# A change to a kernel

A Trainium2 kernel in raw Bass. Each change is traced through the code before it is run; then its result is given, and at the end why.

## The inputs

The reference program's inputs, by name, type and shape:

~~~text
x: float32 [16, 128, 1024]
ctx_4096: float32 [16, 128, 1024]
g_xattn: float32 [2]
g_ffn: float32 [2]
L0_xattn_Wq: float32 [1024, 1024]
L0_xattn_bq: float32 [1024]
L0_xattn_Wk: float32 [1024, 1024]
L0_xattn_bk: float32 [1024]
L0_xattn_Wv: float32 [1024, 1024]
L0_xattn_bv: float32 [1024]
L0_xattn_interference: float32 [16, 4, 4]
L0_xattn_amp: float32 [1]
L0_xattn_Wo: float32 [1024, 1024]
L0_xattn_bo: float32 [1024]
L0_ffn_W: float32 [1024, 1024]
L0_ffn_bias: float32 [1024]
L0_ffn_A: float32 [16, 16, 1024]
L0_ffn_Bf: float32 [16, 1024, 16]
L0_ffn_coeffs: float32 [16]
L0_ffn_scales: float32 [16]
L1_xattn_Wq: float32 [128, 128]
L1_xattn_bq: float32 [128]
L1_xattn_Wk: float32 [128, 128]
L1_xattn_bk: float32 [128]
L1_xattn_Wv: float32 [128, 128]
L1_xattn_bv: float32 [128]
L1_xattn_Wo: float32 [128, 128]
L1_xattn_bo: float32 [128]
L1_ffn_weight: float32 [1024, 1024]
L1_ffn_bias: float32 [1024]
L1_ffn_centroids: float32 [64, 1024]
L1_ffn_assignments: int32 [1024]
~~~

## The kernel

This version passes the check below. Parts that the changes do not touch are left out, as marked.

~~~python
from contextlib import ExitStack
import numpy as np
import concourse.bass as bass
from concourse import mybir
F32 = mybir.dt.float32
F32R = mybir.dt.float32r
BF16 = mybir.dt.bfloat16
I32 = mybir.dt.int32
ALU = mybir.AluOpType
ACT = mybir.ActivationFunctionType
X = mybir.AxisListType.X
P = 128
B = 16
D = 1024
NC = D // P
TOK = B * P
M = 4
HD = 16
HP = 32
UH = 8
NU = D // (UH * HD)
WIN, PADL = 16, 8
TSTEP = P - WIN
NT1 = 9
NCL = 64
QS = 0.25
RAW = 4
START = 32
def done(t):
    return t + START + 1
def free(t, depth=2):
    return t + START + 1 - depth
def t_range(i):
    if i == 0:
        return 0, PADL + TSTEP, 0
    t0 = PADL + TSTEP * i
    return t0, TSTEP if i < NT1 - 1 else D - t0, t0 - PADL
# ... lines 38 to 49 left out
def scope(nc, ctx):
    def sb(name, shape, dt=F32):
        return ctx.enter_context(nc.sbuf_tensor(name, shape, dt))
    def ps(name, shape, dt=F32):
        return ctx.enter_context(nc.psum_tensor(name, shape, dt))
    def sem(name):
        ctx.sems.append(nc.alloc_semaphore(name=name))
        return ctx.sems[-1]
    return sb, ps, sem
def begin(eng, *sems):
    for s in sems:
        eng.sem_inc(s, START)
def one_ahead(eng, turns, first, second, started=False):
# ... lines 63 to 73 left out
        sb, ps, sem = scope(nc, ctx)
# ... lines 75 to 83 left out
        unit = sb("unit", [P, D])
# ... lines 85 to 138 left out
    def __init__(self, nc, ctx, e, name, src, scale=1.0, share=None, raw=None):
        sb, ps, sem = scope(nc, ctx)
        self.e, self.src, self.scale = e, src, scale
# ... lines 142 to 173 left out
        at = (slice(None), slice(4 * h, 4 * h + 4), bass.ts(RAW * i + k, P))
# ... lines 175 to 199 left out
        sb, ps, sem = scope(nc, ctx)
        self.src, self.lowrank, self.raw, self.a, self.bt = src, lowrank, raw, a, bt
# ... lines 202 to 212 left out
        for dst, src in ((self.ce[:, 0, :], co), (self.ce[:, 1, :], sc),
                         (self.bt, bt.rearrange("(k p) n -> p k n", p=P)),
                         (self.a, a.rearrange("(k p) n -> p k n", p=P))):
# ... lines 216 to 263 left out
        sb, ps, sem = scope(nc, ctx)
        self.rows = src.rearrange("(o p) c -> o p c", p=P)
# ... lines 266 to 297 left out
        sb, ps, sem = scope(nc, ctx)
# ... lines 299 to 330 left out
    G = B // 2
    with Stage(nc) as ctx:
        sb, ps, sem = scope(nc, ctx)
# ... lines 334 to 338 left out
        tb = ps("q_tb", [P, 4, 512]); qb = ps("q_qb", [P, 4, 512])
        x_in = [sem(f"q_x_in{k}") for k in range(4)]
        normed = sem("q_normed"); turned = sem("q_turned"); xhi = sem("q_xhi"); xlo = sem("q_xlo")
# ... lines 342 to 435 left out
    G = B // 2
    with Stage(nc) as ctx:
        sb, ps, sem = scope(nc, ctx)
# ... lines 439 to 538 left out
def staggered(eng, units, per_loop, stages, between=None, at=0, started=()):
    top = max(lead for lead, _ in stages)
    assert top <= per_loop
    def step(i, s, last):
        for lead, f in stages:
            place = s + lead
            if place < 0 or (last and place >= per_loop) or (s < 0 and f in started):
                continue
            turn = i + 1 if place >= per_loop else i
            f(per_loop * turn + place % per_loop, place % per_loop, turn)
    for s in range(-top, 0):
        if between and s == at:
            between()
        step(0, s, False)
    if between and at == 0:
        between()
    turns = units // per_loop
    with eng.Fori(0, turns - 1) as i:
        for s in range(per_loop):
            step(i, s, False)
    for s in range(per_loop):
        step(turns - 1, s, True)
class Units:
    def __init__(self, layer):
        self.layer = layer
        self.per_batch = NU if layer == 0 else NT1
        self.group = 4 if layer == 0 else 3
        self.per_loop = 16 if layer == 0 else 36
        self.batches = self.per_loop // self.per_batch
        self.groups = self.per_loop // self.group
        self.ahead = self.group + 4
    def rows(self, s):
        return P if self.layer == 0 else t_range(s % NT1)[1]
    def group_rows(self, s):
        first = s - s % self.group
        return max(self.rows(first + j) for j in range(self.group))
    def first(self, s):
        return s % self.per_batch == 0
    def group_first(self, s):
        return s % self.group == 0
    def group_last(self, s):
        return s % self.group == self.group - 1
    def nth_group(self, s, i):
# ... lines 582 to 589 stand in the diff
    G, L, upb = un.group, un.ahead, un.per_batch
    R = UH * G
    E = layer
    D3 = 2 + E
    with Stage(nc) as ctx:
        sb, ps, sem = scope(nc, ctx)
        if layer == 0:
            pairs, length, shifts = 16, P, 1
        else:
            pairs, length, shifts = 4, D, G
# ... lines 600 to 633 stand in the diff
        block = ctx.enter_context(nc.Block())
        def twice(a):
            return a.rearrange("r p x -> (r p) x").unsqueeze(1).to_broadcast([64, 2, a.shape[2]])
        def by_head(bank):
            return bank.rearrange("p b (h x) -> p (b h) x", h=4)
        def place(s):
            if layer == 0:
                return s // 4, slice(4 * (s % 4), 4 * (s % 4) + 4), slice(0, P), slice(0, P)
            t0, m, w0 = t_range(s % NT1)
            return s // NT1, slice(0, 4), slice(t0, t0 + m), slice(w0, w0 + P)
        @block.sync
# ... lines 645 to 652 stand in the diff
                    return
                slot, b = s // 4, un.batches * i + s // NU
                sp.wait_ge(st_done, done(u - 13))
                part = slice(s // 4 % 2 * pairs * P, (s // 4 % 2 + 1) * pairs * P)
                sp.dma_start(qs[:, slot].rearrange("p s t -> p (s t)").bitcast(F32),
                             twice(e.q0[b][:, :, part])).then_inc(qk_in[slot], 16)
                sp.dma_start(ks[:, slot].rearrange("p s t -> p (s t)").bitcast(F32),
                             e.k0[b][:, :, part].rearrange("r j x -> (r j) x")).then_inc(qk_in[slot], 16)
            def load_batch(u, s, i):
                if s % NT1:
                    return
                slot, b = s // NT1, un.batches * i + s // NT1
                sp.wait_ge(st_done, done(u - 28))
                sp.dma_start(qs[:, slot].rearrange("p s t -> p (s t)").bitcast(F32),
                             twice(e.q1[b])).then_inc(qk_in[slot], 16)
                sp.dma_start(ks[:, slot].rearrange("p s t -> p (s t)").bitcast(F32),
                             e.k1[b].rearrange("r j x -> (r j) x")).then_inc(qk_in[slot], 16)
            def load_values(u, s, i):
                if s % upb:
                    return
                slot, b = s // upb % 2, un.batches * i + s // upb
                sp.wait_ge(v_ready, free(b))
                flat = vraw[:, slot]
                if layer == 0:
                    sp.dma_start(flat, e.v0[b]).then_inc(v_in[slot], 16)
                else:
                    rows = e.v1[b]
                    windows = bass.AP(rows.tensor, rows.offset, [[P, P], [TSTEP * P, NT1], [1, P]])
                    sp.dma_start(flat, windows).then_inc(v_in[slot], 16)
            def store(u, s, i):
                slot, b = s // upb % 2, un.batches * i + s // upb
# ... lines 684 to 704 stand in the diff
                w.start(pool)
            def values(b, s, nth):
                pool.wait_ge(v_in[s], 16 * (nth + 1))
# ... lines 708 to 722 stand in the diff
                        w.load(pool, i)
                    for s in range(2):
                        values(2 * i + s, s, i)
# ... lines 726 to 728 left out
            def batch_values(u, s, i):
                if un.first(s):
                    values(un.batches * i + s // upb, s // upb % 2, un.batches // 2 * i + s // upb // 2)
            def mask(u, s, i):
                m = un.rows(s)
                kind = {None: 1, 0: 0, 1: 2}[un.edge(s)]
                pool.wait_ge(expd, done(u))
# ... lines 736 to 742 stand in the diff
            staggered(pool, B * upb, un.per_loop, [(2, mask), (6, batch_values)])
        @block.vector
        def _(dve):
# ... lines 746 to 752 stand in the diff
                m = un.rows(s)
                dve.wait_ge(scored, done(u))
                to = nmax[0:m, s // G % 2, :].rearrange("p (a x) -> p a x", a=2)
                if layer == 0:
                    to = to[:, :, 4 * (s % 4):4 * (s % 4) + 4]
                else:
                    to = to.rearrange("p a (j t) -> p a t j", t=G)[:, :, s % G, :]
                if un.edge(s) is None:
                    dve.tensor_reduce(to, s_bank[0:m].rearrange("p b (h x) -> p b h x", h=4), X, ALU.max,
                                      negate=True).then_inc(maxed, 1)
                    return
                nth = 2 * un.batches * i + 2 * (s // NT1) + un.edge(s)
# ... lines 765 to 794 stand in the diff
                act.wait_ge(valued, free(u, D3))
                act.activation(pt[:, s % D3, :, 0:m], by_head(st_bank[:, 2 * k:2 * k + 2, :])[:, :, 0:m],
                               ACT.Exp).then_inc(expd, 1)
            def shift(u, s, i):
                if not un.group_last(s):
                    return
                g, k, mg = un.nth_group(s, i), s // G % 2, un.group_rows(s)
# ... lines 802 to 808 stand in the diff
                    return
                for tile in range(G):
# ... lines 811 to 829 stand in the diff
                if layer == 0:
                    if s % 4 == 0:
                        pe.wait_ge(qk_in[slot], 32 * (i + 1))
                elif un.first(s):
                    pe.wait_ge(qk_in[slot], 32 * (i + 1))
                pe.wait_ge(maxed, free(u, 1))
                if layer == 1:
                    kind = {None: 1, 0: 0, 1: 2}[un.edge(s)]
                    for bank in range(2):
                        pe.matmul(s_bank[0:m, bank, :], identb[:, 0:m],
                                  band[:, kind, :, :].rearrange("p h t -> p (h t)"), start=True, stop=False,
                                  skip_group_check=True)
                for j in range(4):
                    for half in range(2):
                        at = slice(64 * half, 64 * half + 64)
                        a = pe.matmul(s_bank[0:m, half, j * P:(j + 1) * P], qs[at, slot, js.start + j, q],
                                      ks[at, slot, js.start + j, k], start=layer == 0, stop=True,
                                      skip_group_check=True)
                a.then_inc(scored, 1)
            def turn_max(u, s, i):
                if not un.group_last(s):
# ... lines 851 to 858 stand in the diff
                if un.group_first(s):
                    nth = un.groups // 2 * i + s // G // 2
                    pe.wait_ge(shift_in[s // G % 2], 16 * shifts * (nth + 1))
                pe.wait_ge(expd, free(u))
                for j in range(4):
                    for half in range(2):
                        at = slice(64 * half, 64 * half + 64)
                        a = pe.matmul(st_bank[:, st + half, j * P:j * P + m], ks[at, slot, js.start + j, k],
                                      qs[at, slot, js.start + j, q], start=True, stop=True,
                                      skip_group_check=True)
# ... lines 869 to 898 stand in the diff
    with Stage(nc) as ctx:
        sb, ps, sem = scope(nc, ctx)
        if ln_on:
            ln = Norm(nc, ctx, n + "ln")
        xin = sb(n + "xin", [P, 4, D])
        rows = sb(n + "rows", [P, 4, D])
# ... lines 905 to 907 left out
        tb = ps(n + "tb", [P, 4, 512]); gb = ps(n + "gb", [P, 4, 512])
        bias_in = sem(n + "bias_in"); masked = sem(n + "masked")
        x_in = [sem(n + f"x_in{k}") for k in range(4)]
        ready = sem(n + "ready") if ln_on else None
        turned = sem(n + "turned"); xhi = sem(n + "xhi"); xlo = sem(n + "xlo"); mm = sem(n + "mm")
        based = sem(n + "based"); gated = sem(n + "gated"); summed = sem(n + "res_added")
        out_sem = [sem(n + f"out{k}") for k in range(2)]
        block = ctx.enter_context(nc.Block())
        loads = 1 if ln_on else 2
        halves = lambda a: a.rearrange("p (a b) -> p a b", a=2)
        @block.sync
        def _(sp):
            begin(sp, *out_sem)
            def load(t, s, i):
# ... lines 922 to 928 stand in the diff
                sp.dma_start(dst[t], out[:, s % 2, :]).then_inc(out_sem[s % 2], 16)
            load(0, 0, 0)
            sp.dma_start(biasb[:], bias.partition_broadcast(P)).then_inc(bias_in, 16)
# ... lines 932 to 934 left out
            for k in range(2):
                sp.wait_ge(out_sem[k], 16 * (B // 2) + START)
# ... lines 937 to 941 left out
        def _(dve):
# ... lines 943 to 946 left out
            if mask is not None:
                dve.tensor_tensor(biasb[:], biasb[:], mask, ALU.mult).then_inc(masked, 1)
            if mask is not None:
                dve.wait_ge(masked, 1)
            def normalise(t, s, i):
                k = s % 2
                dve.wait_ge(x_in[s], 16 * loads * (i + 1))
                if ln_on:
                    dve.wait_ge(turned, free(t))
                    ln.run(dve, t, k, xin[:, s, :], rows[:, k, :]).then_inc(ready, 1)
                    dve.wait_ge(ready, done(t))
                dve.scalar_tensor_tensor(xin[:, s, :], biasb[:], gate(t), xin[:, s, :],
                                         ALU.mult, ALU.add).then_inc(based, 1)
            def turned_lo(t, s, i):
# ... lines 961 to 967 stand in the diff
                k = s % 2
                dve.wait_ge(mm, done(t))
                dve.wait_ge(based, t + 1)
                dve.wait_ge(out_sem[k], 16 * (2 * i + s // 2) + START)
                if mask is None:
                    dve.scalar_tensor_tensor(halves(out[:, k, :]), gb[:, 2 * k:2 * k + 2, :], gate(t),
                                             halves(xin[:, s, :]), ALU.mult, ALU.add).then_inc(summed, 1)
                    return
                dve.scalar_tensor_tensor(halves(out[:, k, :]), gb[:, 2 * k:2 * k + 2, :], gate(t),
                                         halves(mask), ALU.mult, ALU.mult).then_inc(gated, 1)
                dve.wait_ge(gated, t + 1)
                dve.tensor_tensor(out[:, k, :], out[:, k, :], xin[:, s, :], ALU.add).then_inc(summed, 1)
            staggered(dve, B, 4, [(2, normalise), (1, turned_lo), (0, output)])
        @block.scalar
        def _(act):
# ... lines 983 to 1005 stand in the diff
                return three_passes(pe, gb[:, 2 * k + h, :], lambda x, c: xt[x][:, k, c, :],
                                    lambda y, c: (w.hi, w.lo)[y][:, c, h * 512:(h + 1) * 512], range(NC))
            def first_half(t, s, i):
                pe.wait_ge(xlo, done(t))
                pe.wait_ge(summed, free(t))
                half(t, s, 0)
# ... lines 1012 to 1021 stand in the diff
        ln1 = Norm(nc, ctx, "fln"); ln2 = Norm(nc, ctx, "pln")
        shared = sb("f0_shared", [P, 8, D])
        w = LowRankWeight(nc, ctx, "f0", e.i["WfT0"], (e.i["A0"], e.i["BfT0"], e.i["coeffs"], e.i["scales"]),
# ... lines 1025 to 1030 left out
        wt = sb("p1_wt", [P, 4, P]); b = sb("p1_b", [P, 4]); bvb = sb("p1_bvb", [P, P])
        xn = sb("p1_xn", [P, 2, D]); cin = sb("p1_cin", [P, 2, D]); vout = sb("p1_v", [P, 2, NC, P])
        banks = ps("f0_banks", [P, 8, 512])
        tb, gb, pb, vb = banks[:, 0:2, :], banks[:, 2:4, :], banks[:, 4:6, :], banks[:, 6:8, :]
        w_in = sem("p1_w_in"); scaled = sem("p1_scaled"); bias_in = sem("f0_bias_in")
        x_in = [sem(f"f0_x_in{k}") for k in range(4)]; c_in = [sem(f"p1_c_in{k}") for k in range(2)]
        ready = sem("f0_ready"); turned = sem("f0_turned"); xhi = sem("f0_xhi"); xlo = sem("f0_xlo")
        mm = sem("f0_mm"); based = sem("f0_based"); summed = sem("f0_res_added")
        normed = sem("p1_normed"); pmm = [sem("p1_qmm"), sem("p1_kmm")]; hi = [sem("p1_qhi"), sem("p1_khi")]
        lo = [sem("p1_qlo"), sem("p1_klo")]; vmm = sem("p1_vmm"); vdone = sem("p1_vdone")
        x_out = [sem(f"f0_x_out{k}") for k in range(2)]; v_out = [sem(f"p1_v_out{k}") for k in range(2)]
        qk_out = [[sem(f"p1_{c}_out{k}") for k in range(2)] for c in "qk"]
        block = ctx.enter_context(nc.Block())
        halves = lambda a: a.rearrange("p (a b) -> p a b", a=2)
# ... lines 1045 to 1168 left out
        def _(pe):
# ... lines 1170 to 1187 left out
            def project(j, other, late):
                def run(t, s, i):
# ... lines 1190 to 1194 left out
                    src = (cin if j else xn)[:, s % 2, :]
# ... lines 1196 to 1212 left out
def select(nc, e, w):
    with Stage(nc) as ctx:
        sb, ps, sem = scope(nc, ctx)
        ln = Norm(nc, ctx, "seln")
# ... lines 1217 to 1233 stand in the diff
        out_sem = [sem(f"se_out{k}") for k in range(2)]
        block = ctx.enter_context(nc.Block())
        halves = lambda a: a.rearrange("p (a b) -> p a b", a=2)
        def batches(eng, stages):
            pairs = [(lead, lambda t, place, i, f=f: f(t, place % 2, place, i)) for lead, f in stages]
            staggered(eng, B, 4, pairs)
        @block.sync
        def _(sp):
            begin(sp, *out_sem)
            for dst, src in ((wt[:], e.i["WT1"][:, 3, :]), (b[:], e.i["b1"]),
                             (cent[:], e.i["centT"].rearrange("(c p) n -> p c n", p=P)),
# ... lines 1245 to 1252 stand in the diff
                sp.wait_ge(summed, done(t))
                sp.dma_start(e.x3[t], x3[:, s, :]).then_inc(out_sem[s], 16)
            batches(sp, [(3, load), (0, store)])
            for k in range(2):
                sp.wait_ge(out_sem[k], 16 * (B // 2) + START)
# ... lines 1258 to 1267 left out
        def _(dve):
# ... lines 1269 to 1290 left out
            def choose(t, s, place, i):
                dve.wait_ge(expd, done(t))
                dve.tensor_reduce(total[:], ex[:, s, :], X, ALU.add).then_inc(small, 1)
                dve.wait_ge(small, 4 * t + 1)
                dve.reciprocal(share[:], total[:]).then_inc(small, 1)
                dve.wait_ge(small, 4 * t + 2)
                dve.tensor_scalar(hits[:], ex[:, s, :], share[:, 0:1], 0.01, ALU.mult, ALU.is_gt).then_inc(small, 1)
# ... lines 1298 to 1301 left out
                dve.tensor_scalar(e.token_gate[:, bass.ds(t, 1)], any_[:], e.gate[:, 3:4], None,
                                  ALU.mult).then_inc(chosen, 1)
            batches(dve, [(3, residual), (1, lowest), (0, choose)])
# ... lines 1305 to 1320 stand in the diff
                act.wait_ge(logit, free(t))
                act.activation(xt[:, s].rearrange("p (a c) t -> p a (c t)", a=2), xb[:], ACT.Copy).then_inc(x_out, 1)
            def exponential(t, s, place, i):
# ... lines 1324 to 1339 stand in the diff
                pe.wait_ge(x_out, free(t, 1))
                for c in range(NC):
                    m = pe.transpose(xb[:, c // 4, c % 4 * P:(c % 4 + 1) * P], xn[:, s, c * P:(c + 1) * P],
                                     e.ident[:])
                m.then_inc(x_turned, 1)
            def logits(t, s, place, i):
                pe.wait_ge(x_out, done(t))
                pe.wait_ge(expd, free(t, 1))
# ... lines 1348 to 1354 stand in the diff
            for h in range(2):
                m = pe.matmul(ob[:, h, :], sel[:], onehot[:, h * 512:(h + 1) * 512], start=True, stop=True)
            m.then_inc(fin_pe, 1)
# ... lines 1358 to 1365 left out
        e.row_mask = scope(nc, ctx)[0]("row_mask", [P, D])
# ... lines 1367 to 1369 left out
def program(nc, ins, out, stages=99):
    e = Env()
    e.i = ins
    dram = lambda name, shape, dt=F32: nc.dram_tensor(name, shape, dt).ap()
    e.q0 = dram("q0", [B, 32, 2, 32 * P]); e.k0 = dram("k0", [B, 32, 4, 32 * P])
    e.v0 = dram("v0", [B, P, D])
# ... lines 1376 to 1382 stand in the diff
        e.gate = sb("gate", [P, 4])
        e.token_gate = sb("token_gate", [P, B])
        e.out = out
        e.bqf = sb("bqf", [P, NC]); e.bkf = sb("bkf", [P, NC]); e.bvf = sb("bvf", [P, D])
# ... lines 1387 to 1389 left out
def layout(x, ctx_4096, g_xattn, g_ffn, L0_xattn_Wq, L0_xattn_bq, L0_xattn_Wk, L0_xattn_bk, L0_xattn_Wv, L0_xattn_bv,
           L0_xattn_interference, L0_xattn_amp, L0_xattn_Wo, L0_xattn_bo, L0_ffn_W, L0_ffn_bias, L0_ffn_A, L0_ffn_Bf,
           L0_ffn_coeffs, L0_ffn_scales, L1_xattn_Wq, L1_xattn_bq, L1_xattn_Wk, L1_xattn_bk, L1_xattn_Wv,
           L1_xattn_bv, L1_xattn_Wo, L1_xattn_bo, L1_ffn_weight, L1_ffn_bias, L1_ffn_centroids,
           L1_ffn_assignments):
    part, free_ = np.arange(P)[:, None], np.arange(P)[None, :]
    h, d, i = part // 64, part // 4 % 16, part % 4
# ... lines 1397 to 1422 stand in the diff
    c = np.ascontiguousarray
    f = np.float32
    return {
# ... lines 1426 to 1432 stand in the diff
        "x": x, "ctx": ctx_4096, "ctxT": c(ctx_4096.reshape(TOK, D).T),
        "Wq0": L0_xattn_Wq, "Wk0": L0_xattn_Wk, "Wv0": L0_xattn_Wv,
        "bq0": col(L0_xattn_bq), "bk0": col(L0_xattn_bk), "bv0": col(L0_xattn_bv),
        "WoT0": c(L0_xattn_Wo.T[heads0]), "bo0": L0_xattn_bo,
        "WfT0": c(L0_ffn_W.T), "bf0": L0_ffn_bias,
# ... lines 1438 to 1444 stand in the diff
    }
def kernel(**inputs):
    import concourse.bacc as bacc
# ... lines 1448 to 1456 left out
~~~

## The check

Each version is built for the chip and then run in the instruction-level simulator with its race detector on. The run must end, and the outputs must be finite and agree with the reference within bounds. A version can fail by a data race, a semaphore race, a deadlock, NaN or inf, wrong values, a read of memory that it has not written, or a refusal by the build. The simulator fills memory that was never written with NaN and refuses most reads of bytes that still belong to an earlier tile. The race detector takes semaphore waits and drains, with what follows from them, as order. Queue order serves between TensorE's matmuls and transposes, except in the row-tile case below; on another engine it does not order a compute instruction's write after an earlier compute instruction's read, whatever the distance. It also counts as data races, when nothing orders them, two engines on one PSUM bank and 32-partition quadrant, reads included; two matmuls from different row tiles of one tiling mode into one bank and quadrant; and two Pool instructions in which different Q7 cores both read or both write the same 16 partitions, the cores being counted from each operand's start partition. A wait on an engine's compute instruction covers its earlier compute instructions. Most reads of SBUF or PSUM bytes last written under another tensor's name are refused, padding included.

## Change 1, to the kernel above

~~~diff
--- before.py
+++ after.py
@@ -582,8 +582,6 @@
         return self.groups * i + s // self.group
     def edge(self, s):
         return {0: 0, NT1 - 1: 1}.get(s % NT1) if self.layer == 1 else None
-    def group_edge(self, s):
-        return {0: 0, NT1 // 3 - 1: 1}.get(s % NT1 // 3) if self.layer == 1 else None
 def attend(nc, e, layer, w=None):
     un = Units(layer)
     n = f"a{layer}_"
@@ -600,34 +598,35 @@
         qs = sb(n + "qs", [P, 4, pairs, length], F32R)
         ks = sb(n + "ks", [P, 4, pairs, length], F32R)
         vraw = sb(n + "vraw", [P, 2, upb * P])
-        vz = sb(n + "vz", [P, 2, 4 * upb, 3 * HD])
-        ones = sb(n + "ones", [P, 3 * HD])
-        nmax = sb(n + "nmax", [P, 2, R])
+        vpad = sb(n + "vpad", [P, 2, UH * upb, HP])
+        nmax = sb(n + "nmax", [P, 2, R], F32R)
         nrow = sb(n + "nrow", [R, 2, P], F32R)
         pt = sb(n + "pt", [P, D3, UH, P])
-        rinv = sb(n + "rinv", [P, 2, P])
-        att = sb(n + "att", [P, 2, D])
+        osb = sb(n + "osb", [P, 2, 2, P])
+        rinv = sb(n + "rinv", [P, 2, UH])
+        att = sb(n + "att", [P, 2, upb * P])
+        stores = 1 if layer == 0 else 3
         mark = sb(n + "mark", [P, 1])
         if layer == 1:
             bandf = sb(n + "bandf", [P, 2, 3, P])
             band = sb(n + "band", [P, 3, 4, P], BF16)
             bandi = sb(n + "bandi", [P, 3, P], I32)
             identb = sb(n + "identb", [P, P], BF16)
-            edges = sb(n + "edges", [P, 2])
+            edges = sb(n + "edges", [P, 2, 2])
             raw = sb(n + "raw", [P, UH])
-            pad_ln = sb(n + "pad_ln", [R, 2, P])
-            pad_sel = sb(n + "pad_sel", [R, 4, 2 * HD])
-            pad_in = sb(n + "pad_in", [R, 2, P])
-            pad_exp = sb(n + "pad_exp", [R, 2, P])
+            low = sb(n + "low", [P, 2, UH])
+            epad = sb(n + "epad", [P, 2, UH])
+            den = sb(n + "den", [P, UH])
         s_bank = ps(n + "s_bank", [P, 2, 512]); st_bank = ps(n + "st_bank", [P, 4, 512])
-        n_bank = ps(n + "n_bank", [P, 1, 512]); o_bank = ps(n + "o_bank", [P, 1, 512])
+        b_bank = ps(n + "b_bank", [P, 1, 512]); o_bank = ps(n + "o_bank", [P, 1, 512])
         zeroed = sem(n + "zeroed"); const = sem(n + "const")
         qk_in = [sem(n + f"qk_in{k}") for k in range(4)]
         v_in = [sem(n + f"v_in{k}") for k in range(2)]
         v_ready = sem(n + "v_ready")
         scored = sem(n + "scored"); maxed = sem(n + "maxed"); turned = sem(n + "turned"); rowed = sem(n + "rowed")
         shift_in = [sem(n + f"shift_in{k}") for k in range(2)]
-        padded = sem(n + "padded"); pad_done = sem(n + "pad_done"); padmax = sem(n + "padmax")
+        padmax = sem(n + "padmax"); lowed = sem(n + "lowed"); pad_done = sem(n + "pad_done")
+        ev_o = sem(n + "ev_o"); back = sem(n + "back")
         masked = sem(n + "masked"); st_done = sem(n + "st_done"); expd = sem(n + "expd"); valued = sem(n + "valued")
         inv = sem(n + "inv"); normed = sem(n + "normed")
         out_sem = [sem(n + f"out{k}") for k in range(2)]
@@ -645,8 +644,7 @@
         def _(sp):
             begin(sp, *out_sem)
             if layer == 1:
-                for dst, src in ((bandf[:], e.i["band"]), (edges[:], e.i["edges"]), (pad_ln[:], e.i["pad_ln"]),
-                                 (pad_sel[:], e.i["pad_sel"])):
+                for dst, src in ((bandf[:], e.i["band"]), (edges[:], e.i["edges"])):
                     sp.dma_start(dst, src).then_inc(const, 16)
             def load_half(u, s, i):
                 if s % 4:
@@ -684,21 +682,27 @@
                 if s % upb != upb - 1:
                     return
                 sp.wait_ge(normed, done(u))
-                sp.dma_start((e.att0 if layer == 0 else e.att1)[b], att[:, slot, :]).then_inc(out_sem[slot], 16)
+                if layer == 0:
+                    sp.dma_start(e.att0[b], att[:, slot, :]).then_inc(out_sem[slot], 16)
+                    return
+                for t0, m, tile, tiles in ((*t_range(0)[:2], 0, 1), (*t_range(1)[:2], 1, NT1 - 2),
+                                           (*t_range(NT1 - 1)[:2], NT1 - 1, 1)):
+                    dst = e.att1[b][t0:t0 + m * tiles, :].rearrange("(n r) o -> r n o", n=tiles)
+                    src = att[0:m, slot, tile * P:(tile + tiles) * P].rearrange("p (n o) -> p n o", n=tiles)
+                    sp.dma_start(dst, src).then_inc(out_sem[slot], 16)
             if layer == 0:
                 staggered(sp, B * upb, un.per_loop, [(0, store), (14, load_half), (10, load_values)])
             else:
                 staggered(sp, B * upb, un.per_loop, [(0, store), (18, load_batch), (14, load_values)])
             for k in range(2):
-                sp.wait_ge(out_sem[k], 16 * (B // 2) + START)
+                sp.wait_ge(out_sem[k], 16 * stores * (B // 2) + START)
         @block.gpsimd
         def _(pool):
             pool.memset(mark[:], 0.0)
-            pool.memset(nmax[:], 0.0)
-            pool.memset(ones[:], 1.0)
-            pool.memset(vz[:], 0.0).then_inc(zeroed, 1)
+            pool.memset(nmax[:].bitcast(F32), 0.0)
+            pool.memset(vpad[:], 0.0).then_inc(zeroed, 1)
             pool.wait_ge(zeroed, 1)
-            pool.memset(ones[:, HD:2 * HD], 0.0).then_inc(zeroed, 1)
+            pool.memset(vpad[:, :, :, HD:HD + 1], 1.0).then_inc(zeroed, 1)
             pool.wait_ge(zeroed, 2)
             begin(pool, v_ready)
             if w:
@@ -708,15 +712,12 @@
                 pool.wait_ge(valued, upb * (b - 1) + START)
                 pool.wait_ge(v_ready, free(b, 1))
                 pool.tensor_tensor(mark[:], mark[:], mark[:], ALU.mult)
-                for a in range(2):
-                    dst = vz[:, s, :, 2 * HD * a:2 * HD * a + HD]
-                    if layer == 0:
-                        src = vraw[:, s].rearrange("p (o a d m) -> p a m o d", a=2, d=HD, m=4)[:, a]
-                        cp = pool.tensor_copy(dst.rearrange("p (m o) d -> p m o d", m=4), src)
-                    else:
-                        src = vraw[:, s].rearrange("p (x a d) -> p a x d", a=2, d=HD)[:, a]
-                        cp = pool.tensor_copy(dst, src)
-                cp.then_inc(v_ready, 1)
+                if layer == 0:
+                    pool.tensor_copy(vpad[:, s, :, 0:HD].rearrange("p (m x) d -> p m x d", m=4),
+                                     vraw[:, s].rearrange("p (x d m) -> p m x d", d=HD, m=4)).then_inc(v_ready, 1)
+                else:
+                    pool.tensor_copy(vpad[:, s, :, 0:HD],
+                                     vraw[:, s].rearrange("p (h d) -> p h d", d=HD)).then_inc(v_ready, 1)
             if layer == 0:
                 with pool.Fori(0, B // 2) as i:
                     if w:
@@ -736,7 +737,7 @@
                 p = pt[:, s % D3, :, 0:m]
                 pool.tensor_tensor(p.bitcast(I32), p.bitcast(I32), bandi[:, kind, 0:m].unsqueeze(1).to_broadcast([P, UH, m]),
                                    ALU.mult).then_inc(masked, 1)
-            pool.wait_ge(const, 64)
+            pool.wait_ge(const, 32)
             pool.tensor_copy(bandi[:], bandf[:, 1]).then_inc(zeroed, 1)
             pool.wait_ge(zeroed, 3)
             begin(pool, masked)
@@ -746,7 +747,7 @@
             begin(dve, maxed, normed)
             dve.wait_ge(zeroed, 2)
             if layer == 1:
-                dve.wait_ge(const, 64)
+                dve.wait_ge(const, 32)
                 dve.tensor_copy(band[:], bandf[:, 0].unsqueeze(2).to_broadcast([P, 3, 4, P]))
                 dve.tensor_copy(identb[:], e.ident[:]).then_inc(const, 1)
             def maximum(u, s, i):
@@ -765,30 +766,36 @@
                 dve.tensor_reduce(raw[0:m, :], by_head(s_bank)[0:m], X, ALU.max, negate=True).then_inc(padmax, 1)
                 dve.wait_ge(padmax, nth + 1)
                 dve.tensor_scalar(to, raw[0:m, :].rearrange("p (a j) -> p a j", a=2),
-                                  edges[0:m, un.edge(s):un.edge(s) + 1], None, ALU.min).then_inc(maxed, 1)
-            def pads(u, s, i):
-                ed = un.group_edge(s)
-                if ed is None or not un.group_last(s):
-                    return
-                dve.wait_ge(rowed, un.nth_group(s, i) + 1)
-                mg = un.group_rows(s)
-                dve.tensor_tensor(pad_in[:, ed, 0:mg], nrow[:, s // G % 2, 0:mg].bitcast(F32), pad_ln[:, ed, 0:mg],
-                                  ALU.add).then_inc(padded, 1)
+                                  edges[0:m, un.edge(s), 1:2], None, ALU.min).then_inc(maxed, 1)
+                dve.wait_ge(maxed, done(u))
+                dve.tensor_scalar(low[0:m, un.edge(s), :].rearrange("p (a j) -> p a j", a=2), to.bitcast(F32), 0.0,
+                                  None, ALU.min).then_inc(lowed, 1)
             def divide(u, s, i):
                 m, k = un.rows(s), s % 2
-                dve.wait_ge(valued, done(u))
-                dve.reciprocal(rinv[:, k, 0:m], o_bank[:, 0, P:P + m]).then_inc(inv, 1)
-                dve.wait_ge(inv, u + 1)
-                slot = s // upb % 2
-                if un.first(s):
-                    dve.wait_ge(out_sem[slot], 16 * (un.batches // 2 * i + s // upb // 2) + START)
-                to = slice(s % upb * P, s % upb * P + P) if layer == 0 else place(s)[2]
-                dve.tensor_tensor(att[:, slot, to], o_bank[:, 0, 0:m], rinv[:, k, 0:m],
+                dve.wait_ge(back, done(u))
+                o = b_bank[0:m, 0, 0:2 * P].rearrange("p (h d) -> p h d", d=HP)
+                if un.edge(s) is None:
+                    steps = u + 1 if layer == 0 else u + 2 * un.batches * i + 2 * (s // NT1) + 2
+                    dve.reciprocal(rinv[0:m, k, :], o[:, :, HD]).then_inc(inv, 1)
+                else:
+                    ed = un.edge(s)
+                    steps = u + 2 * un.batches * i + 2 * (s // NT1) + 2 + ed
+                    dve.wait_ge(pad_done, 2 * un.batches * i + 2 * (s // NT1) + ed + 1)
+                    dve.scalar_tensor_tensor(den[0:m, :], epad[0:m, ed, :], edges[0:m, ed, 0:1], o[:, :, HD],
+                                             ALU.mult, ALU.add).then_inc(inv, 1)
+                    dve.wait_ge(inv, steps - 1)
+                    dve.reciprocal(rinv[0:m, k, :], den[0:m, :]).then_inc(inv, 1)
+                dve.wait_ge(inv, steps)
+                slot, unit = s // upb % 2, s % upb
+                if unit == 0:
+                    dve.wait_ge(out_sem[slot], 16 * stores * (un.batches // 2 * i + s // upb // 2) + START)
+                dve.tensor_tensor(att[0:m, slot, unit * P:(unit + 1) * P].rearrange("p (h d) -> p h d", d=HD),
+                                  o[:, :, 0:HD], rinv[0:m, k, :].unsqueeze(2).to_broadcast([m, UH, HD]),
                                   ALU.mult).then_inc(normed, 1)
-            staggered(dve, B * upb, un.per_loop, [(0, divide), (L - 1 + E, pads), (L + 1 + E, maximum)])
+            staggered(dve, B * upb, un.per_loop, [(0, divide), (L + 1 + E, maximum)])
         @block.scalar
         def _(act):
-            begin(act, expd)
+            begin(act, expd, ev_o)
             def exponential(u, s, i):
                 m, k = un.rows(s), s % 2
                 act.wait_ge(st_done, done(u))
@@ -802,7 +809,7 @@
                 nth = un.groups // 2 * i + s // G // 2
                 act.wait_ge(turned, g + 1)
                 act.wait_ge(shift_in[k], 16 * shifts * nth)
-                act.activation(nrow[:, k, 0:mg], n_bank[0:R, 0, 0:mg], ACT.Copy).then_inc(rowed, 1)
+                act.activation(nrow[:, k, 0:mg], b_bank[0:R, 0, 2 * P:2 * P + mg], ACT.Copy).then_inc(rowed, 1)
                 act.wait_ge(rowed, g + 1)
                 if layer == 0:
                     act.dma_start(qs[0:65:64, s // 4, :, :].bitcast(F32), nrow[:, k, :].bitcast(F32)).then_inc(shift_in[k], 16)
@@ -811,19 +818,25 @@
                     slot, js, q, _ = place(s - s % G + tile)
                     act.dma_start(qs[0:65:64, slot, :, q].bitcast(F32),
                                   nrow[tile:R:G, k, 0:q.stop - q.start].bitcast(F32)).then_inc(shift_in[k], 16)
+            def value_out(u, s, i):
+                m, k = un.rows(s), s % 2
+                act.wait_ge(valued, done(u))
+                act.wait_ge(back, free(u))
+                act.activation(osb[:, k, :, 0:m], o_bank[:, 0, 0:2 * P].rearrange("p (g t) -> p g t", g=2)[:, :, 0:m],
+                               ACT.Copy).then_inc(ev_o, 1)
             def pads(u, s, i):
-                ed = un.group_edge(s)
-                if ed is None or not un.group_last(s):
-                    return
-                act.wait_ge(padded, 2 * un.batches * i + 2 * (s // NT1) + ed + 1)
-                act.activation(pad_exp[:, ed, 0:un.group_rows(s)], pad_in[:, ed, 0:un.group_rows(s)], ACT.Exp).then_inc(pad_done, 1)
-            staggered(act, B * upb, un.per_loop, [(2 + E, exponential), (L - 2 + E, pads), (L + E, shift)])
+                ed = un.edge(s)
+                if ed is not None:
+                    m, nth = un.rows(s), 2 * un.batches * i + 2 * (s // NT1) + ed
+                    act.wait_ge(lowed, nth + 1)
+                    act.activation(epad[0:m, ed, :], low[0:m, ed, :], ACT.Exp).then_inc(pad_done, 1)
+            staggered(act, B * upb, un.per_loop, [(L + E, shift), (2 + E, exponential), (1, value_out), (4, pads)])
         @block.tensor
         def _(pe):
-            begin(pe, scored, st_done, valued)
+            begin(pe, scored, st_done, valued, back)
             pe.wait_ge(zeroed, 2)
             if layer == 1:
-                pe.wait_ge(const, 65)
+                pe.wait_ge(const, 33)
             def score(u, s, i):
                 slot, js, q, k = place(s)
                 m = un.rows(s)
@@ -851,8 +864,9 @@
                     return
                 g, mg = un.nth_group(s, i), un.group_rows(s)
                 pe.wait_ge(maxed, done(u))
-                pe.wait_ge(rowed, g)
-                pe.transpose(n_bank[0:R, 0, 0:mg], nmax[0:mg, s // G % 2, :], e.ident[0:mg, 0:mg]).then_inc(turned, 1)
+                pe.wait_ge(normed, done(u - L - E - 1))
+                pe.transpose(b_bank[0:R, 0, 2 * P:2 * P + mg], nmax[0:mg, s // G % 2, :].bitcast(F32),
+                             e.ident[0:mg, 0:mg]).then_inc(turned, 1)
             def score_t(u, s, i):
                 slot, js, q, k = place(s)
                 m, st = un.rows(s), 2 * (s % 2)
@@ -869,30 +883,27 @@
                 a.then_inc(st_done, 1)
             def value(u, s, i):
                 m, k = un.rows(s), s % D3
-                slot, ed = s // upb % 2, un.edge(s)
+                slot = s // upb % 2
                 if un.first(s):
                     pe.wait_ge(v_ready, done(un.batches * i + s // upb))
                 pe.wait_ge(masked if layer else expd, done(u))
+                pe.wait_ge(ev_o, free(u, 1))
+                for half in range(2):
+                    for j in range(4):
+                        a = pe.matmul(o_bank[32 * j:32 * j + 32, 0, half * P:half * P + m],
+                                      vpad[:, slot, UH * (s % upb) + 2 * j + half, :], pt[:, k, 4 * half + j, 0:m],
+                                      start=True, stop=True, skip_group_check=True)
+                a.then_inc(valued, 1)
+            def turn_back(u, s, i):
+                m, k = un.rows(s), s % 2
+                pe.wait_ge(ev_o, done(u))
                 pe.wait_ge(normed, free(u, 1))
-                if ed is not None:
-                    pe.wait_ge(pad_done, 2 * un.batches * i + 2 * (s // NT1) + ed + 1)
-                for half in range(2):
-                    at = slice(HD * half, HD * half + 2 * HD)
-                    for j in range(4):
-                        pe.matmul(o_bank[32 * j:32 * j + 32, 0, 0:m], vz[:, slot, 4 * (s % upb) + j, at],
-                                  pt[:, k, 4 * half + j, 0:m], start=half == 0, stop=half == 1, skip_group_check=True)
-                for half in range(2):
-                    at = slice(HD * half, HD * half + 2 * HD)
-                    for j in range(4):
-                        a = pe.matmul(o_bank[32 * j:32 * j + 32, 0, P:P + m], ones[:, at],
-                                      pt[:, k, 4 * half + j, 0:m], start=half == 0, stop=half == 1 and ed is None,
-                                      skip_group_check=True)
-                if ed is not None:
-                    for j in range(4):
-                        a = pe.matmul(o_bank[32 * j:32 * j + 32, 0, P:P + m], pad_sel[:, j, :],
-                                      pad_exp[:, ed, 0:m], start=False, stop=True, skip_group_check=True)
-                a.then_inc(valued, 1)
-            staggered(pe, B * upb, un.per_loop, [(L + 1 + E, score), (2 + E, score_t), (1, value), (L + E, turn_max)])
+                if un.group_last((s + L + E) % un.per_loop):
+                    pe.wait_ge(rowed, un.nth_group((s + L + E) % un.per_loop, i) + un.groups * ((s + L + E) // un.per_loop) + 1)
+                for g in range(2):
+                    a = pe.transpose(b_bank[0:m, 0, g * P:(g + 1) * P], osb[:, k, g, 0:m], e.ident[:])
+                a.then_inc(back, 1)
+            staggered(pe, B * upb, un.per_loop, [(L + 1 + E, score), (2 + E, score_t), (L + E, turn_max), (1, value), (0, turn_back)])
 def gemm(nc, e, name, w, src, resid, gate, bias, dst, mask=None):
     n = name + "_"
     ln_on = src is None
@@ -922,7 +933,7 @@
                 sp.wait_ge(summed, free(t, 4))
                 sp.dma_start(xin[:, s, :], resid[t]).then_inc(x_in[s], 16)
                 if not ln_on:
-                    sp.wait_ge(xlo, free(t, 4))
+                    sp.wait_ge(turned, free(t, 4))
                     sp.dma_start(rows[:, s, :], src[t]).then_inc(x_in[s], 16)
             def store(t, s, i):
                 sp.wait_ge(summed, done(t))
@@ -961,7 +972,7 @@
                 k = s % 2
                 dve.wait_ge(xhi, done(t))
                 dve.tensor_tensor(xt[1][:, k].rearrange("p (a c) t -> p a (c t)", a=2),
-                                  tb[:, 2 * k:2 * k + 2, :] if ln_on else halves(rows[:, s, :]),
+                                  tb[:, 2 * k:2 * k + 2, :],
                                   xt[0][:, k].rearrange("p (a c) t -> p a (c t)", a=2).bitcast(F32),
                                   ALU.subtract).then_inc(xlo, 1)
             def output(t, s, i):
@@ -983,23 +994,23 @@
             begin(act, xhi)
             def turned_hi(t, s, i):
                 k = s % 2
-                if ln_on:
-                    act.wait_ge(turned, done(t))
-                else:
-                    act.wait_ge(x_in[s], 16 * loads * (i + 1))
+                act.wait_ge(turned, done(t))
                 act.wait_ge(mm, free(t))
                 act.activation(xt[0][:, k].rearrange("p (a c) t -> p a (c t)", a=2),
-                               tb[:, 2 * k:2 * k + 2, :] if ln_on else halves(rows[:, s, :]), ACT.Copy).then_inc(xhi, 1)
+                               tb[:, 2 * k:2 * k + 2, :], ACT.Copy).then_inc(xhi, 1)
             staggered(act, B, 4, [(0, turned_hi)])
         @block.tensor
         def _(pe):
             begin(pe, turned, mm)
             def turn(t, s, i):
-                pe.wait_ge(ready, done(t))
+                if ln_on:
+                    pe.wait_ge(ready, done(t))
+                else:
+                    pe.wait_ge(x_in[s], 16 * loads * (i + 1))
                 pe.wait_ge(xlo, free(t))
                 for c in range(NC):
                     m = pe.transpose(tb[:, 2 * (s % 2) + c // 4, c % 4 * P:(c % 4 + 1) * P],
-                                     rows[:, s % 2, c * P:(c + 1) * P], e.ident[:])
+                                     rows[:, s % 2 if ln_on else s, c * P:(c + 1) * P], e.ident[:])
                 m.then_inc(turned, 1)
             def half(t, s, h):
                 k = s % 2
@@ -1012,10 +1023,7 @@
             def second_half(t, s, i):
                 half(t, s, 1).then_inc(mm, 1)
             w.ready(pe)
-            if ln_on:
-                staggered(pe, B, 4, [(0, first_half), (1, turn), (0, second_half)])
-            else:
-                staggered(pe, B, 4, [(0, first_half), (0, second_half)])
+            staggered(pe, B, 4, [(0, first_half), (1, turn), (0, second_half)])
 def ffn0_project1(nc, e):
     with Stage(nc) as ctx:
         sb, ps, sem = scope(nc, ctx)
@@ -1217,17 +1225,17 @@
         wt = sb("se_wt", [P, P]); b = sb("se_b", [P, 4]); gbo = sb("se_gbo", [P, 1])
         cent = sb("se_cent", [P, NC, NCL]); iota = sb("se_iota", [NCL, 1])
         assign = sb("se_assign", [NCL, D], I32); onehot = sb("se_onehot", [NCL, D])
-        a_in = sb("se_a", [P, 4, D]); x2 = sb("se_x2", [P, 4, D])
-        delta = sb("se_delta", [P, 2, D])
+        a_in = sb("se_a", [P, 4, NC, P]); x2 = sb("se_x2", [P, 4, D])
+        att_t = sb("se_att_t", [P, 2, D]); delta = sb("se_delta", [P, 2, D])
         x3 = sb("se_x3", [P, 2, D]); xn = sb("se_xn", [P, 2, D]); xt = sb("se_xt", [P, 2, NC, P])
         low = sb("se_low", [P, 2, 2]); ex = sb("se_ex", [P, 2, NCL]); total = sb("se_total", [P, 1]); share = sb("se_share", [P, 1])
         hits = sb("se_hits", [P, NCL]); seen = sb("se_seen", [P, NCL]); any_ = sb("se_any", [P, 1])
         ones = sb("se_ones", [P, 1]); sel = sb("se_sel", [NCL, P])
-        ob = ps("se_ob", [P, 4, 512]); xb = ps("se_xb", [P, 2, 512])
+        ab = ps("se_ab", [P, 2, 512]); ob = ps("se_ob", [P, 2, 512]); xb = ps("se_xb", [P, 2, 512])
         lb = ps("se_lb", [P, 1, 512]); cb = ps("se_cb", [P, 1, 512])
         w_in = sem("se_w_in"); prep = sem("se_prep")
         a_in_sem = [sem(f"se_a_in{k}") for k in range(4)]; x2_in = [sem(f"se_x2_in{k}") for k in range(4)]
-        o_mm = sem("se_o_mm"); o_out = sem("se_o_out")
+        a_turned = sem("se_a_turned"); a_out = sem("se_a_out"); o_mm = sem("se_o_mm"); o_out = sem("se_o_out")
         summed = sem("se_summed"); normed = sem("se_normed"); x_turned = sem("se_x_turned")
         x_out = sem("se_x_out"); logit = sem("se_logit"); lowed = sem("se_lowed"); expd = sem("se_expd")
         small = sem("se_small"); lows = sem("se_lows"); chosen = sem("se_chosen"); fin = sem("se_fin"); fin_pe = sem("se_fin_pe")
@@ -1245,8 +1253,8 @@
                              (iota[:], e.i["iota"]), (assign[:], e.i["assign"].partition_broadcast(NCL))):
                 sp.dma_start(dst, src).then_inc(w_in, 16)
             def load(t, s, place, i):
-                sp.wait_ge(o_mm, free(t, 4))
-                sp.dma_start(a_in[:, place, :], e.att1[t]).then_inc(a_in_sem[place], 16)
+                sp.wait_ge(a_turned, free(t, 4))
+                sp.dma_start(a_in[:, place], e.att1[t].rearrange("(c p) o -> p c o", p=P)).then_inc(a_in_sem[place], 16)
                 sp.wait_ge(summed, free(t, 4))
                 sp.dma_start(x2[:, place, :], e.x2[t]).then_inc(x2_in[place], 16)
             def store(t, s, place, i):
@@ -1305,16 +1313,20 @@
             dve.wait_ge(fin_pe, 1)
             dve.tensor_scalar(sel[:], cb[0:NCL, 0, 0:1].to_broadcast([NCL, P]), 1.0, None, ALU.min).then_inc(fin, 1)
             dve.wait_ge(fin_pe, 2)
-            dve.tensor_copy(halves(e.row_mask[:]), ob[:, 0:2, :]).then_inc(fin, 1)
+            dve.tensor_copy(halves(e.row_mask[:]), ob[:]).then_inc(fin, 1)
             dve.wait_ge(fin, 2)
         @block.scalar
         def _(act):
-            begin(act, o_out, x_out, expd)
+            begin(act, a_out, o_out, x_out, expd)
             act.wait_ge(prep, 2)
+            def attention_out(t, s, place, i):
+                act.wait_ge(a_turned, done(t))
+                act.wait_ge(o_mm, free(t))
+                act.activation(halves(att_t[:, s, :]), ab[:], ACT.Copy).then_inc(a_out, 1)
             def projected(t, s, place, i):
                 act.wait_ge(o_mm, done(t))
                 act.wait_ge(summed, free(t))
-                act.activation(halves(delta[:, s, :]), ob[:, 2 * s:2 * s + 2, :], ACT.Identity, bias=gbo[:],
+                act.activation(halves(delta[:, s, :]), ob[:], ACT.Identity, bias=gbo[:],
                                scale=e.gate[:, 1:2]).then_inc(o_out, 1)
             def rows_out(t, s, place, i):
                 act.wait_ge(x_turned, done(t))
@@ -1324,16 +1336,22 @@
                 act.wait_ge(lowed, done(t))
                 act.activation(ex[:, s, :], lb[:, 0, 0:NCL], ACT.Exp, bias=low[:, s, 1:2],
                                scale=10.0).then_inc(expd, 1)
-            batches(act, [(3, projected), (2, rows_out), (1, exponential)])
+            batches(act, [(3, projected), (4, attention_out), (2, rows_out), (1, exponential)])
         @block.tensor
         def _(pe):
-            begin(pe, o_mm, x_turned, logit)
+            begin(pe, a_turned, o_mm, x_turned, logit)
             pe.wait_ge(prep, 2)
+            def turn_attention(t, s, place, i):
+                pe.wait_ge(a_in_sem[place], 16 * i + 16)
+                pe.wait_ge(a_out, free(t, 1))
+                for c in range(NC):
+                    m = pe.transpose(ab[:, c // 4, c % 4 * P:(c % 4 + 1) * P], a_in[:, place, c, :], e.ident[:])
+                m.then_inc(a_turned, 1)
             def project(t, s, place, i):
-                pe.wait_ge(a_in_sem[place], 16 * i + 16)
-                pe.wait_ge(o_out, free(t))
+                pe.wait_ge(a_out, done(t))
+                pe.wait_ge(o_out, free(t, 1))
                 for h in range(2):
-                    m = pe.matmul(ob[:, 2 * s + h, :], wt[:], a_in[:, place, h * 512:(h + 1) * 512], start=True, stop=True)
+                    m = pe.matmul(ob[:, h, :], wt[:], att_t[:, s, h * 512:(h + 1) * 512], start=True, stop=True)
                 m.then_inc(o_mm, 1)
             def turn_rows(t, s, place, i):
                 pe.wait_ge(normed, done(t))
@@ -1348,7 +1366,7 @@
                 for c in range(NC):
                     m = pe.matmul(lb[:, 0, 0:NCL], xt[:, s, c, :], cent[:, c, :], start=(c == 0), stop=(c == NC - 1))
                 m.then_inc(logit, 1)
-            batches(pe, [(3, project), (2, turn_rows), (1, logits)])
+            batches(pe, [(3, project), (4, turn_attention), (2, turn_rows), (1, logits)])
             pe.wait_ge(chosen, done(B - 1))
             pe.matmul(cb[0:NCL, 0, 0:1], seen[:], ones[:], start=True, stop=True).then_inc(fin_pe, 1)
             pe.wait_ge(fin, 1)
@@ -1376,7 +1394,7 @@
     e.att0 = dram("att0", [B, P, D])
     e.x1 = dram("x1", [B, P, D]); e.x2 = dram("x2", [B, P, D]); e.x3 = dram("x3", [B, P, D])
     e.q1 = dram("q1", [B, 32, 2, 4 * D]); e.k1 = dram("k1", [B, 32, 4, 4 * D])
-    e.v1 = dram("v1", [B, D, P]); e.att1 = dram("att1", [B, P, D])
+    e.v1 = dram("v1", [B, D, P]); e.att1 = dram("att1", [B, D, P])
     with ExitStack() as ctx:
         sb, ps, sem = scope(nc, ctx)
         e.ident = sb("ident_sb", [P, P]); e.fold = sb("fold", [P, NC, P])
@@ -1397,26 +1415,21 @@
     d2, h2 = free_ // 4 % 16, free_ // 2 % 2
     j = 2 * (free_ % 2) + free_ // 64
     same = (h == h2) & (d == d2)
-    u0, j0, a0, d0 = np.ix_(np.arange(NU), np.arange(4), np.arange(2), np.arange(HD))
-    pp, o0 = (4 * u0 + j0) // NC, (4 * u0 + j0) % NC
-    heads0 = (o0 * P + pp // 2 * 64 + d0 * M + 2 * (pp % 2) + a0).reshape(-1)
+    mh, blk, odd, d3 = np.arange(4)[:, None, None, None], np.arange(NC)[:, None, None], np.arange(2)[:, None], np.arange(HD)
+    heads0 = (blk * P + mh // 2 * 64 + d3 * M + 2 * (mh % 2) + odd).reshape(4, 2, 4, 2, HD).transpose(0, 1, 3, 2, 4)
+    heads0 = heads0.reshape(-1)
+    heads1 = (np.arange(4)[:, None] * 32 + np.arange(2)[:, None, None] * HD + np.arange(HD)).reshape(-1)
     pairs1 = (np.arange(4) * 32 + np.arange(32)[:, None]).reshape(-1)
-    band, edges = np.full((P, 2, 3, P), 0.0, np.float32), np.zeros((P, 2), np.float32)
+    band, edges = np.full((P, 2, 3, P), 0.0, np.float32), np.zeros((P, 2, 2), np.float32)
     for n, tile in enumerate((0, 1, NT1 - 1)):
         t0, m, w0 = t_range(tile)
         off = w0 + free_ - (t0 + part)
         band[:, 0, n, :] = np.where((off >= -PADL) & (off < WIN - PADL), 0.0, -1e30)
         band[:, 1, n, :] = band[:, 0, n, :].T == 0
-    pad_ln, pad_sel = np.full((2, 4, 3, 2, P), -1e30, np.float32), np.zeros((2, 4, 3, 4, 2, HD), np.float32)
     for n, tile in enumerate((0, NT1 - 1)):
         t = t_range(tile)[0] + np.arange(P)
-        count = np.maximum(0, PADL - t) + np.maximum(0, t + WIN - PADL - D)
-        count[t_range(tile)[1]:] = 0
-        edges[:, n] = np.where(count > 0, 0.0, 3e38)
-        pad_ln[:, :, tile % 3, n, :] = np.where(count > 0, np.log(np.maximum(count, 1)), -1e30)
-    for a in range(2):
-        for j2 in range(4):
-            pad_sel[a, j2, :, j2, a, :] = 1.0
+        edges[:, n, 0] = np.maximum(0, PADL - t) + np.maximum(0, t + WIN - PADL - D)
+        edges[:, n, 1] = np.where(edges[:, n, 0] > 0, 0.0, 3e38)
     col = lambda b: np.ascontiguousarray(b.reshape(-1, P).T)
     coef = np.broadcast_to(L0_xattn_interference.reshape(NC, 2, 1, M, M), (NC, 2, HD, M, M))
     er = lambda w: np.ascontiguousarray(np.broadcast_to(w[:, None], (16, 16)).reshape(2, P).T)
@@ -1426,7 +1439,7 @@
         "ident": np.eye(P, dtype=f),
         "rep_mask": same.astype(f),
         "perm": (same & (i == j)).astype(f),
-        "band": band, "edges": edges, "pad_ln": pad_ln.reshape(24, 2, P), "pad_sel": pad_sel.reshape(24, 4, 2 * HD),
+        "band": band, "edges": edges,
         "iota": np.arange(NCL, dtype=f)[:, None],
         "coef": c(coef.reshape(NC, P, M).transpose(1, 0, 2)),
         "amp": L0_xattn_amp, "g_xattn": g_xattn, "g_ffn": g_ffn,
@@ -1438,7 +1451,7 @@
         "A0": c(L0_ffn_A.reshape(256, D)), "BfT0": c(L0_ffn_Bf.transpose(0, 2, 1).reshape(256, D)),
         "coeffs": er(L0_ffn_coeffs), "scales": er(L0_ffn_scales),
         "WT1": c(np.stack([w.T for w in (L1_xattn_Wq[pairs1], L1_xattn_Wk[pairs1], L1_xattn_Wv,
-                                       L1_xattn_Wo)], 1)),
+                                       L1_xattn_Wo[:, heads1])], 1)),
         "b1": c(np.stack([L1_xattn_bq[pairs1], L1_xattn_bk[pairs1], L1_xattn_bv, L1_xattn_bo], 1)), "bv1": L1_xattn_bv,
         "WfT1": c(L1_ffn_weight.T), "bf1": L1_ffn_bias,
         "centT": c(L1_ffn_centroids.T), "assign": L1_ffn_assignments,
~~~

### Trace

1. Hunks in order.
   - `Units`: `group_edge` is removed; `edge` and `nth_group` stay.
   - `attend` allocation: `vz`, `ones` and the `pad_*` tiles go. `vpad`, `osb`, `low`, `epad`, `den` arrive, and `rinv`, `att`, `nmax`, `edges` are reshaped. `n_bank` becomes `b_bank`. Semaphores `lowed`, `ev_o`, `back` are new.
   - Sync queue: fewer constants (32, not 64); layer 1 stores three pieces per batch.
   - Pool: memsets and value copies go to `vpad`.
   - Vector: `pads` leaves; `divide` reads `b_bank`; edge units use `low`, `epad`, `den`.
   - Scalar: `shift` reads `b_bank` columns 256 up; `value_out` and new `pads` are added.
   - Tensor: `turn_max` writes `b_bank`; `value` writes `o_bank` once per head; `turn_back` is new.
   - `gemm`: the non-normalised path now transposes `rows`.
   - `select`: transposes attention through `ab`; `ob` shrinks to two banks.
   - `program`, `layout`: `att1` shape, head orders, edge tables.

2. PSUM and SBUF space. In `attend` the banks are 2 + 4 + 1 + 1 = 8. In `select` they are `ab` 2, `ob` 2, `xb` 2, `lb` 1, `cb` 1 = 8. Both equal the 8 banks per partition. In SBUF, layer 0 grows by 4096 for `vpad` and 2048 for `osb`, less 192 for `ones` and 960 for `rinv`, about 5 KB. The total includes tiles in left-out lines and cannot be formed.

3. First writes of `vpad`. The Pool engine runs `pool.memset(vpad[:], 0.0).then_inc(zeroed, 1)`, waits for 1, sets column 16 to 1.0, and waits for 2. PE has `pe.wait_ge(zeroed, 2)`. Columns 0 to 15 are copied per batch before `v_ready`. With `vpad[..., :]` of 32 columns, each matmul fills all 32 partitions of its `o_bank` quadrant, so `osb` has no unwritten row. `start=True` clears only bits, and none of these matmuls accumulates. This closes.

4. `o_bank` turnover. `value(u)` waits `pe.wait_ge(ev_o, free(u, 1))`, which is `u + 32`. With START 32 that means `value_out(u-1)` has finished. `value_out(u)` waits `valued` done(u), and `back` free(u) before reusing `osb[:, u % 2]`. No two engines meet on the bank.

5. `b_bank` now has four users. Does PE's `turn_max` collide with the Vector read in `divide`? In layer 0, L = 8 and E = 0. At base step s the PE order is score(s+9), score_t(s+2), turn_max(s+8), value(s+1), turn_back(s). `turn_max(u)` waits `normed` done(u-9), which is base unit s-1, the last one turned back. So `divide(s-1)` is over. `turn_back(s)` waits `normed` free(s, 1), the same unit. This closes for the Vector engine.

6. Does `turn_max` overwrite columns that `shift` still reads, now that `pe.wait_ge(rowed, g)` is gone? First groups: turn_max(3) at s = -5, turn_max(7) at s = -1. Between them PE runs score_t(0) at s = -2, which waits `shift_in[0]` ≥ 16. That DMA is issued after `act.wait_ge(rowed, g + 1)`, so the read is over. For later groups the wait on `rowed` in `turn_back` serves.

7. Can `turn_back(0)` at s = 0 run while `shift(7)` reads the bank? At s = 0, (0+8) % 16 = 8 is not a group's last unit, so there is no `rowed` wait. `turn_back(0)` waits `ev_o` done(0) = 33. On the Scalar queue the stage order is shift, exponential, value_out, so at s = -1 shift(7) precedes value_out(0). The check says a wait on an engine's compute instruction covers its earlier compute instructions, and both are activations here. This closes.

8. The `rowed` wait in a middle trip. Layer 0 has per_loop 16, group 4, groups 4, and 16 × 8 = 128 units, so turns = 8. At s = 3, i = 0: (3+8) % 16 = 11, which is group-last. The wait is nth_group(11, 0) + 4·0 + 1 = 2 + 0 + 1 = 3. turn_max(11) has just been issued, and shift(11) brings `rowed` to 3. At s = 11, i = 0: 19 % 16 = 3; the wait is 0 + 4·1 + 1 = 5, and turn_max(19), group 4, was issued in that step. The formula is right while the look-ahead exists.

9. The same wait in the last trip. `staggered` ends with `step(turns - 1, s, True)`, where `last and place >= per_loop` skips a stage whose place passes the loop. At s = 11, turn_max and shift have place 19 ≥ 16 and are skipped. `turn_back` has lead 0, place 11, and runs with i = 7. Its test `un.group_last((s + L + E) % un.per_loop)` gives 19 % 16 = 3, true. The wait is nth_group(3, 7) + 4·1 + 1 = 28 + 0 + 4 + 1 = 33.

10. Can `rowed` reach 33? Its printed increment is in `shift`, `ACT.Copy).then_inc(rowed, 1)`, once for each group-last unit: 128 / 4 = 32. Does START raise it? Scalar runs `begin(act, expd, ev_o)`, PE begins `scored, st_done, valued, back`, Vector `maxed, normed`, Sync `out_sem`, Pool `v_ready` and, in layer 1, `masked`. `rowed` is in none. It also counts from zero in `act.wait_ge(rowed, g + 1)`. Its final value is 32, so PE stops at turn_back for unit 123. Then `back` never reaches done(123), `divide(123)` waits, and the last store waits on `normed`. No engine can supply the missing increment.

11. Layer 1 would do the same: L + E = 8, group 3, per_loop 36, 12 groups, 144 units, 48 increments. At s = 30 in the last turn, 38 % 36 = 2 is group-last, and the wait is 12·3 + 0 + 12 + 1 = 49.

12. Vector tail in layer 0. `divide` writes `rinv[0:m, k, :]`; the read by unit u-2 ended before `back` done(u), through `normed` free(u, 1). `inv` counts u + 1 in layer 0. The broadcast multiply has one PSUM tensor input, `o`, and one SBUF input, which the Trainium skill's PSUM page permits on VectorE. This closes.

13. `gemm` without normalisation: `turn` waits `x_in[s]` at 16·2·(i+1) and reads `rows[:, s]`; the reload waits `turned` free(t, 4). In `select`, `turn_attention` waits `a_out` free(t, 1) before rewriting `ab`, and `project` waits `o_out` free(t, 1) before rewriting `ob`. Both close.

14. Weighing. The certain fault is the unguarded `rowed` wait in the last turn: 33 wanted, 32 given, on every schedule, in the first attention stage to finish. Nothing traced before it races or reads unwritten bytes. A space refusal remains a small chance, since left-out tiles hide the total. The forecast is a hang.

Verdict before the run: it deadlocks (chance of passing: 3 in 100).

### Result

The version deadlocked.

~~~text
DeadlockException: Deadlock detected!
simulate(): machine quiescent with 35 timeline(s) still parked — deadlock:
  core 0 I-4183: parked on SemWait { wait: SyncWait { sync_type: semaphore, id: 128, ant_name: Some("a0_normed"), wait_mode: sem_ge_imm, wait_value: Some(160), wait_reg: None }, receive_overhead_ns: 0 }
  core 0 I-4544: parked on SemWait { wait: SyncWait { sync_type: semaphore, id: 122, ant_name: Some("a0_back"), wait_mode: sem_ge_imm, wait_value: Some(156), wait_reg: None }, receive_overhead_ns: 7 }
  core 0 I-4862: parked on SemWait { wait: SyncWait { sync_type: semaphore, id: 124, ant_name: Some("a0_st_done"), wait_mode: sem_ge_imm, wait_value: Some(159), wait_reg: None }, receive_overhead_ns: 4 }
[cut]
~~~

## Trying a fix

Steps 9 and 10 found this fault. `a0_back` 156 is `divide(123)`'s wait, `a0_normed` 160 is `store` at unit 127, and `a0_st_done` 159 is `exponential(126)`. All three sit behind `turn_back(123)`, parked on `rowed` 33. Step 11's layer 1 shares the line.

~~~diff
--- before.py
+++ after.py
@@ -895,14 +895,15 @@
                                       start=True, stop=True, skip_group_check=True)
                 a.then_inc(valued, 1)
+            def shifted(u, s, i):
+                if un.group_last(s):
+                    pe.wait_ge(rowed, un.nth_group(s, i) + 1)
             def turn_back(u, s, i):
                 m, k = un.rows(s), s % 2
                 pe.wait_ge(ev_o, done(u))
                 pe.wait_ge(normed, free(u, 1))
-                if un.group_last((s + L + E) % un.per_loop):
-                    pe.wait_ge(rowed, un.nth_group((s + L + E) % un.per_loop, i) + un.groups * ((s + L + E) // un.per_loop) + 1)
                 for g in range(2):
                     a = pe.transpose(b_bank[0:m, 0, g * P:(g + 1) * P], osb[:, k, g, 0:m], e.ident[:])
                 a.then_inc(back, 1)
-            staggered(pe, B * upb, un.per_loop, [(L + 1 + E, score), (2 + E, score_t), (L + E, turn_max), (1, value), (0, turn_back)])
+            staggered(pe, B * upb, un.per_loop, [(L + 1 + E, score), (2 + E, score_t), (L + E, turn_max), (1, value), (L + E, shifted), (0, turn_back)])
 def gemm(nc, e, name, w, src, resid, gate, bias, dst, mask=None):
     n = name + "_"
~~~

`shifted` has the lead of `turn_max`, so `staggered` skips both together in the last turn; the waits end at 32 and 48. Elsewhere `turn_back` still follows the Scalar read of `b_bank`. New waits before unit 0 follow `turn_max(3)` and `turn_max(7)` in layer 0, whose `shift` needs nothing later from PE. No tile or count changes. Layer 1 and `select`, hidden until now, hold the remaining risk of a race or wrong values. Chance of passing: 83 in 100.

The patched version passed the check.

The run confirms the cause, and layer 1 and `select` passed too, though not on a chip. The patch cures the fault: `shifted` is skipped together with the `shift` it waits for, and from s = 0 on each remaining wait still stands before the `turn_back` of its step. Before unit 0 the new waits hold PE until `shift` has read `b_bank`; steps 6 and 7 had already found the next PE write to the bank kept behind that read in layer 0. No part of the change is lost.

## Why change 1 failed

The rule comes from the code: a semaphore wait must ask for a count that its increments can reach. Before the change `turn_max` held `pe.wait_ge(rowed, g)` itself, so the wait was skipped with its stage and counted only groups already issued, and `n_bank` was no bank that `divide` read. A chip would hang too; the Trainium skill's page on debugging hangs names unsatisfiable semaphore waits as a cause.

The trace in hindsight. The forecast was right, by the real cause; steps 9 and 10 decided it. One detail of step 1 is false, and nothing rests on it: `nmax` is not reshaped, since it stays `[P, 2, R]` and only its type changes, to `F32R`. The last sentence of step 6 is false for `turn_max(11)`: the first `rowed` wait in `turn_back` stands at s = 3, after that `turn_max`. What keeps `turn_max(11)` behind the read by `shift(7)` is the `ev_o` wait that step 7 names, and also the `shift_in[1]` wait of `score_t(4)` at s = 2, so the order still held. Step 11 recounts as well (49 wanted, 48 given), but the failing run stopped before layer 1; the patched version ran through it with the wait moved. Step 2 left the space total open because tiles are left out; the run settles that the build accepted the version. The pass of the patched version agrees with the accesses that steps 3 to 7, 12 and 13 found closed, while step 8's formula is replaced by the count that `shifted` takes from its own place.

To carry over. When a stage of a staggered pipeline waits on a count produced by a stage with a larger lead, evaluate the wait in the last turn, where the leading stage is skipped, and compare it with the total number of increments.
